# A change to a kernel

A Trainium2 kernel in raw Bass. Each change is traced through the code before it is run; then its result is given, and at the end why.

## The inputs

From the reference program:

~~~python
kernel_name = 'mk_prb_d1_jaxref_r8_a0e742'
~~~

The reference program's inputs, by name, type and shape:

~~~text
L0_attn_X: float32 [8, 256, 128]
L0_attn_W_q: float32 [128, 128]
L0_attn_W_k: float32 [128, 128]
L0_attn_W_v: float32 [128, 128]
L0_attn_b_q: float32 [128]
L0_attn_b_k: float32 [128]
L0_attn_b_v: float32 [128]
L0_ffn_Wqkv: float32 [6, 128, 3072]
L0_ffn_q_scale: float32 [6, 64]
L0_ffn_k_scale: float32 [6, 64]
L0_ffn_Wo: float32 [6, 1024, 128]
L0_ffn_ln_g: float32 [6, 128]
L0_ffn_ln_b: float32 [6, 128]
L0_ffn_W1: float32 [6, 128, 682]
L0_ffn_b1: float32 [6, 682]
L0_ffn_W2: float32 [6, 341, 128]
L0_ffn_b2: float32 [6, 128]
~~~

## The kernel

This version passes the check below. Parts that the changes do not touch are left out, as marked.

~~~python
from contextlib import ExitStack
import concourse.bass as bass
import numpy as np
from concourse import mybir
F32 = mybir.dt.float32
F32R = mybir.dt.float32r
BF16 = mybir.dt.bfloat16
ALU = mybir.AluOpType
ACT = mybir.ActivationFunctionType
AX = mybir.AxisListType
P = 128
SEQS, LEN = 8, 256
TILES = LEN // P
DEPTH, HEADS, DH, WIN = 6, 16, 64, 32
INNER = HEADS * DH
PAIRS = HEADS // 2
HID = int(P * 4 * 2 / 3)
HCH = 3
HLAST = HID - 2 * P
STEPS = DEPTH * SEQS
CH = 512
CHH = CH // DH
QKV = 3 * INNER
WLOADS = 8
MASKED = -1.0e30
FIRST, LAST = 2, STEPS - 2
EPS = 1e-5
def nth(per, n, e):
    value = n * per + e
    if isinstance(value, int):
        return max(0, value)
    assert value.min_val > 0
    return value
def live(n):
    return not isinstance(n, int) or 0 <= n < STEPS
def program(nc, X, Wq, Wk, Wv, bq, bk, bv, Wqkv, q_scale, k_scale, Wo, ln_g, ln_b, W1, b1, W2, b2,
            rot_base, masks, ident_f, out):
    ctx = ExitStack()
    with ctx:
        def sb(name, cols, dt=F32):
            return ctx.enter_context(nc.sbuf_tensor(name, [P, cols], dt))
        def sem(name):
            return ctx.enter_context(nc.semaphore(name))
        ident = sb("ident", P)
# ... lines 45 to 48 left out
        x_tok = sb("x_tok", SEQS * TILES * P)
        acc = sb("acc", SEQS * TILES * P)
# ... lines 51 to 57 left out
        rbase = sb("rbase", 4 * TILES * DH)
        scales = sb("scales", 2 * DEPTH * DH)
        rtab = sb("rtab", DEPTH * 4 * TILES * DH)
        xin = sb("xin", TILES * P)
# ... lines 62 to 91 left out
        ht = sb("ht", TILES * HCH * P)
        aw = sb("aw", 3 * P)
        abq = sb("abq", 2)
        abv = sb("abv", P)
        st0 = sb("st0", SEQS * TILES * 6)
        mv0 = sb("mv0", SEQS * TILES * 2)
        ve0 = sb("ve0", SEQS * TILES)
        rs0 = sb("rs0", SEQS * TILES)
        axin = sb("axin", LEN)
        ax = sb("ax", LEN)
        aq = sb("aq", LEN)
        ak = sb("ak", LEN)
        av = sb("av", LEN)
        am2 = sb("am2", TILES)
        ap_ = sb("ap_", TILES * LEN)
        as2 = sb("as2", TILES)
        ar2 = sb("ar2", TILES)
        apt = sb("apt", TILES * LEN)
        bank = [ctx.enter_context(nc.psum_tensor(f"bank{i}", [P, CH], F32)) for i in range(8)]
        pQ = bank[0:2]
        pT, pS, pP, pO, pF, pG = bank[2:8]
        pH = (pG, pF)
        pV = (pG, pG, pS, pO)
        s_const = sem("s_const")
        s_x = sem("s_x")
        s_w = sem("s_w")
        s_zero = sem("s_zero")
        s_rbase = sem("s_rbase")
        s_xready = sem("s_xready")
        s_xin = sem("s_xin")
        s_xt = sem("s_xt")
# ... lines 123 to 172 left out
        s_l0 = sem("s_l0")
        s_l0p = sem("s_l0p")
        s_a = {k: sem("s_a_" + k) for k in ("xin", "t", "x", "qkv", "q", "k", "v", "s", "max", "neg", "exp",
                                            "rec", "pt", "pte", "o", "done")}
        s_fin = sem("s_fin")
        s_out = sem("s_out")
        def layer(n):
            return n // SEQS
        def par(n):
            return (n // SEQS) % 2
        def tokens(t, n, T, k=1):
            return t[:, bass.ds((n % SEQS) * (TILES * P) + T * P, k * P)]
        def heads(a):
            return a.rearrange("p (h c) -> p h c", c=DH)
        def table(n, kind, T, half=None):
            off = layer(n) * (4 * TILES * DH) + (kind * TILES + T) * DH
            w = DH
            if half is not None:
                off, w = off + half * (DH // 2), DH // 2
            return rtab[:, bass.ds(off, w)].unsqueeze(1).to_broadcast([P, CHH, w])
        def over(a, k, w):
            return a.unsqueeze(2).to_broadcast([P, k, w])
        qz5 = qz[:, :].rearrange("p (a w h q) -> p a w h q", a=PAIRS, w=8, h=2)
        kt3 = kt[:, :].rearrange("p (a t) -> p a t", a=PAIRS)
        pz4 = pz[:, :].rearrange("p (b a s c) -> p b a s c", b=2, a=PAIRS, s=2)
        pz5 = pz[:, :].rearrange("p (b a s h q) -> p b a s h q", b=2, a=PAIRS, s=2, h=2)
        ot6 = ot[:, :].rearrange("p (a t s l q) -> p a t s l q", a=PAIRS, t=TILES, s=2, l=2)
        block = ctx.enter_context(nc.Block())
        def chunk_of(i):
            return i * CH, (i if i < 4 else None)
        @block.sync
        def _(sp):
            sp.dma_start(acc[:, :].rearrange("p (s t c) -> p s t c", s=SEQS, t=TILES),
                         X.rearrange("s (t p) c -> p s t c", p=P)).then_inc(s_x, 16)
            for dst, src in ((ident[:, :], ident_f), (maskf[:, :], masks),
                             (rbase[:, :], rot_base),
                             (aw[:, 0:P], Wq), (aw[:, P:2 * P], Wk), (aw[:, 2 * P:3 * P], Wv),
                             (abq[:, 0:1], bq.rearrange("(p a) -> p a", a=1)),
                             (abq[:, 1:2], bk.rearrange("(p a) -> p a", a=1)),
                             (abv[:, :], bv.partition_broadcast(P)),
                             (scales[:, 0:DEPTH * DH], q_scale.rearrange("l c -> (l c)").partition_broadcast(P)),
                             (scales[:, DEPTH * DH:], k_scale.rearrange("l c -> (l c)").partition_broadcast(P)),
                             ):
                sp.dma_start(dst, src).then_inc(s_const, 16)
            for dst, src in ((gain, ln_g), (shift, ln_b)):
                sp.dma_start(dst[:, :], src.rearrange("l c -> c l"), allow_slow_non_contiguous=True)\
                  .then_inc(s_const, 16)
            def weights(l):
                p = l % 2
                sp.dma_start(w_qkv[:, bass.ds(p * QKV, QKV)], Wqkv[bass.ds(l * P, P), :]).then_inc(s_w, 16)
                sp.dma_start(w_o[:, bass.ds(p * PAIRS * P, PAIRS * P)].rearrange("p (a c) -> p a c", a=PAIRS),
                             Wo[bass.ds(l * INNER, INNER), :].rearrange("(a p) c -> p a c", p=P)).then_inc(s_w, 16)
                sp.dma_start(w_1[:, bass.ds(p * 2 * HID, 2 * HID)], W1[bass.ds(l * P, P), :]).then_inc(s_w, 16)
                for j in range(HCH):
                    rows = P if j < 2 else HLAST
                    sp.dma_start(w_2[0:rows, bass.ds(p * HCH * P + j * P, P)],
                                 W2[bass.ds(l * HID + j * P, rows), :]).then_inc(s_w, 16)
                sp.dma_start(w_2[HLAST:HLAST + 1, bass.ds(p * HCH * P + 2 * P, P)], b2[bass.ds(l, 1), :])\
                  .then_inc(s_w, 16)
                sp.dma_start(b_1[:, bass.ds(p * 2 * HID, 2 * HID)],
                             b1[bass.ds(l, 1), :].to_broadcast([P, 2 * HID])).then_inc(s_w, 16)
            weights(0)
            weights(1)
            def copy_v(n):
                sp.wait_ge(s_v, nth(4, n, 3))
                sp.dma_start(vb[WIN:P, 0:INNER], v[0:P - WIN, 0:INNER]).then_inc(s_vb0, 16)
                sp.wait_ge(s_ot, nth(4, n, 0))
                if isinstance(n, int) and n == 0:
                    sp.wait_ge(s_v, 4)
                sp.dma_start(vb[0:WIN, INNER:], v[P - WIN:P, 0:INNER]).then_inc(s_vb1, 16)
                sp.dma_start(vb[WIN:P, INNER:], v[0:P - WIN, INNER:]).then_inc(s_vb1, 16)
# ... lines 244 to 247 left out
            for l in range(1, DEPTH):
                for n in range(l * SEQS, l * SEQS + 3):
                    copy_v(n)
                if l < DEPTH - 1:
                    sp.wait_ge(s_xready, l * SEQS + SEQS)
                    weights(l + 1)
                with sp.Fori(l * SEQS + 3, (l + 1) * SEQS) as n:
                    copy_v(n)
            sp.wait_ge(s_fin, 1)
            sp.dma_start(out.rearrange("s (t p) c -> p s t c", p=P),
                         acc[:, :].rearrange("p (s t c) -> p s t c", s=SEQS, t=TILES)).then_inc(s_out, 16)
            sp.wait_ge(s_out, 16)
        NCONST = 13
        @block.gpsimd
        def _(pool):
            g = nc.gpsimd
            g.memset(minus_half[:, :], -0.5)
            g.memset(eps[:, :], EPS)
            g.memset(qz[:, :], 0.0)
            g.memset(kt[:, :], 0.0)
            g.memset(xs[:, :], 0.0)
            g.memset(xf[:, :], 0.0).then_inc(s_zero, 1)
            pool.wait_ge(s_l0, 2 * SEQS * TILES)
            g.tensor_scalar(ve0[:, :].unsqueeze(2), mv0[:, :].rearrange("p (k a) -> p k a", a=2)[:, :, 1:2],
                            EPS, 1.0, ALU.add, ALU.mult).then_inc(s_l0p, 1)
            pool.wait_ge(s_l0p, 1)
            g.tensor_tensor(rs0[:, :], ve0[:, :], minus_half[:, 0:SEQS * TILES], ALU.pow).then_inc(s_l0p, 1)
            def add(n, T, m):
                i = 4 * T + m
                pool.wait_ge(s_rot, nth(8, n, i + 1))
                pool.wait_ge(s_qt, nth(8, n - 1, 4 * T + 4))
                b = (m % 2) * CH
                g.tensor_tensor(rot[:, i * CH:(i + 1) * CH], t1[:, b:b + CH], t2[:, b:b + CH], ALU.add)\
                 .then_inc(s_add, 1)
            def norms(n, T, k):
                w = slice((2 * T + k) * HEADS, (2 * T + k + 1) * HEADS)
                pool.wait_ge(s_n2c, nth(4, n, 2 * T + k + 1))
                if k:
                    pool.wait_ge(s_ksc, nth(4, n - 1, 2 * T + 2))
                g.tensor_tensor(rnorm[:, w], n2c[:, w], minus_half[:, :], ALU.pow).then_inc(s_rn, 1)
            def scale_q(n, T, m):
                pool.wait_ge(s_add, nth(8, n, 4 * T + m + 1))
                pool.wait_ge(s_rn, nth(4, n, 2 * T + 1))
                c = heads(rot[:, (4 * T + m) * CH:(4 * T + m + 1) * CH])
                r = rnorm[:, T * 2 * HEADS + m * CHH:T * 2 * HEADS + (m + 1) * CHH]
                g.tensor_tensor(c, c, over(r, CHH, DH), ALU.mult).then_inc(s_qsc, 1)
            def divide(n, u):
                pool.wait_ge(s_rec, nth(4, n, u + 1))
                e = heads(es[:, (u % 2) * CH:(u % 2 + 1) * CH])
                g.tensor_tensor(e, e, over(r8[:, (u % 2) * PAIRS:(u % 2 + 1) * PAIRS], PAIRS, DH), ALU.mult)\
                 .then_inc(s_p, 1)
            def rstd_(n):
                pool.wait_ge(s_mv, nth(2, n, 2))
                g.tensor_tensor(ve[:, :].unsqueeze(2), mv[:, :].rearrange("p (k a) -> p k a", a=2)[:, :, 1:2],
                                eps[:, :].unsqueeze(2), ALU.add).then_inc(s_ve, 1)
                pool.wait_ge(s_ve, nth(1, n, 1))
                g.tensor_tensor(rstd[:, :], ve[:, :], minus_half[:, 0:TILES], ALU.pow).then_inc(s_rstd, 1)
            def iteration(n):
# ... lines 306 to 323 left out
                if live(nx):
                    scale_q(nx, 0, 1)
                    add(nx, 0, 3)
                    norms(nx, 0, 1)
                if live(n):
                    divide(n, 2)
                if live(nx):
                    add(nx, 1, 0)
                    add(nx, 1, 1)
                    norms(nx, 1, 0)
                if live(n):
                    divide(n, 3)
                if live(nx):
                    add(nx, 1, 2)
                    scale_q(nx, 1, 0)
                    scale_q(nx, 1, 1)
            for n in range(-1, FIRST):
                iteration(n)
            with pool.Fori(FIRST, LAST) as n:
                iteration(n)
            for n in range(LAST, STEPS + 2):
                iteration(n)
        @block.scalar
        def _(act):
            a = nc.scalar
            act.wait_ge(s_const, 16 * NCONST)
            act.wait_ge(s_zero, 2)
            def first_attention(s):
                act.wait_ge(s_a["t"], nth(1, s, 1))
                a.activation(ax[:, :], pT[:, 0:LEN], ACT.Copy).then_inc(s_a["x"], 1)
                act.wait_ge(s_a["qkv"], nth(3, s, 1))
                a.activation(aq[:, :], pQ[0][:, 0:LEN], ACT.Identity, bias=abq[:, 0:1]).then_inc(s_a["q"], 1)
                act.wait_ge(s_a["qkv"], nth(3, s, 2))
                a.activation(ak[:, :], pQ[1][:, 0:LEN], ACT.Identity, bias=abq[:, 1:2]).then_inc(s_a["k"], 1)
                act.wait_ge(s_a["neg"], nth(1, s, 1))
                for T in range(TILES):
                    a.activation(ap_[:, T * LEN:(T + 1) * LEN], pS[:, T * LEN:(T + 1) * LEN], ACT.Exp,
                                 scale=float(P) ** -0.5, bias=am2[:, T:T + 1],
                                 accum_out=as2[:, T:T + 1]).then_inc(s_a["exp"], 1)
                act.wait_ge(s_a["pt"], nth(1, s, 1))
                a.activation(apt[:, :], pP[:, :], ACT.Copy).then_inc(s_a["pte"], 1)
            first_attention(0)
            with act.Fori(1, SEQS) as s:
                first_attention(s)
            def copy_in(n):
                act.wait_ge(s_xready, nth(1, n, 1))
                act.wait_ge(s_xt, nth(1, n - 1, 1))
                a.activation(xin[:, :], tokens(x_tok, n, 0, TILES), ACT.Copy).then_inc(s_xin, 1)
            def residual(n):
                act.wait_ge(s_mid, nth(2, n, 2))
                a.activation(tokens(x_tok, n, 0, TILES), xm[:, :], ACT.Copy).then_inc(s_res, 1)
            def shifted(n, T):
                act.wait_ge(s_xt, nth(1, n, 1))
                act.wait_ge(s_vp, nth(4, n - 1, 2 * T + 2))
                a.activation(xs[0:64, T * P:(T + 1) * P], pT[0:64, T * P:(T + 1) * P], ACT.Copy).then_inc(s_xs, 1)
                lo = max(1, T * P)
                a.activation(xs[64:P, lo:(T + 1) * P], pT[64:P, lo - 1:(T + 1) * P - 1], ACT.Copy)\
                 .then_inc(s_xs, 1)
            def square(n, T, m):
                i = 4 * T + m
                act.wait_ge(s_qk, nth(8, n, i + 1))
                act.wait_ge(s_n2, nth(8, n, i - 1))
                a.activation(sq[:, (m % 2) * CH:(m % 2 + 1) * CH], pQ[m % 2][:, :], ACT.Square).then_inc(s_sq, 1)
            def copy_v(n, T, c):
                act.wait_ge(s_vp, nth(4, n, 2 * T + c + 1))
                act.wait_ge(s_av, nth(4, n - 1, 2 * T + 1))
                act.wait_ge(s_vb1, nth(32, n - 1, 32))
                if T == 0:
                    act.wait_ge(s_vb0, nth(16, n - 1, 16))
                a.activation(v[:, T * INNER + c * CH:T * INNER + (c + 1) * CH], pV[2 * T + c][:, :], ACT.Copy)\
                 .then_inc(s_v, 1)
            def take_qk(n, T, g):
                act.wait_ge(s_qt, nth(8, n, 4 * T + g + 1))
                act.wait_ge(s_s, nth(4, n - 1, 2 if T == 0 and g < 2 else 4))
                pr = slice(4 * (g % 2), 4 * (g % 2) + 4)
                src = pT[:, :].rearrange("p (a w q) -> p a w q", a=4, w=4)
                if g < 2:
                    for h in range(2):
                        r = slice(64 * h, 64 * h + 64)
                        a.activation(qz5[r, pr, 4 * T:4 * T + 4, h, :], src[r], ACT.Copy).then_inc(s_qte, 1)
                else:
                    a.activation(kt3[:, pr, WIN + T * P:WIN + (T + 1) * P],
                                 pT[:, :].rearrange("p (a t) -> p a t", a=4), ACT.Copy).then_inc(s_qte, 1)
            def exps(n, u):
                act.wait_ge(s_sub, nth(4, n, u + 1))
                act.wait_ge(s_pt, nth(4, n, u - 1))
                a.activation(es[:, (u % 2) * CH:(u % 2 + 1) * CH], pS[:, :], ACT.Exp, scale=8.0)\
                 .then_inc(s_exp, 1)
            def take_p(n, u):
                act.wait_ge(s_pt, nth(4, n, u + 1))
                act.wait_ge(s_av, nth(4, n, u - 1))
                src = pP[:, :].rearrange("p (a s c) -> p a s c", a=4, s=2)
                for odd in range(2):
                    for s in range(2):
                        a.activation(pz4[64 * s:64 * s + 64, u % 2, odd::2, s, :],
                                     src[64 * odd:64 * odd + 64, :, s, :], ACT.Copy).then_inc(s_pte, 1)
            def take_o(n, u):
                T, al = u // 2, 1 - u % 2
                act.wait_ge(s_av, nth(4, n, u + 1))
                act.wait_ge(s_wo, nth(2, n - 1, T + 1))
                a.activation(ot6[:, :, T, :, al, :], pO[:, :].rearrange("p (a s q) -> p a s q", a=PAIRS, s=2),
                             ACT.Copy).then_inc(s_ot, 1)
            def shifted_f(n):
                act.wait_ge(s_f1, nth(1, n, 1))
                a.activation(xf[0:64, :], pF[0:64, 0:LEN], ACT.Copy).then_inc(s_xf, 1)
                a.activation(xf[64:P, 1:LEN], pF[64:P, 0:LEN - 1], ACT.Copy).then_inc(s_xf, 1)
            def gelu(n):
                act.wait_ge(s_gt, nth(2, n, 2))
                a.activation(gt[:, :], gt[:, :], ACT.Gelu).then_inc(s_gg, 1)
            def take_h(n):
                act.wait_ge(s_f5, nth(1, n, 1))
                for T in range(TILES):
                    o = T * HCH * P
                    a.activation(ht[:, o:o + 2 * P], pH[T][:, 0:2 * P], ACT.Copy).then_inc(s_ht, 1)
                    a.activation(ht[0:HLAST, o + 2 * P:o + 3 * P], pH[T][0:HLAST, 2 * P:3 * P], ACT.Copy)\
                     .then_inc(s_ht, 1)
# ... lines 440 to 512 left out
            for n in range(-1, FIRST):
                iteration(n)
            with act.Fori(FIRST, LAST) as n:
                iteration(n)
            for n in range(LAST, STEPS + 2):
                iteration(n)
        @block.vector
        def _(dve):
            d = nc.vector
            d.memset(vb[:, :], 0.0)
            d.memset(pz[:, :], 0.0)
            d.memset(ht[:, :], 1.0)
            dve.wait_ge(s_const, 16 * NCONST)
            d.tensor_copy(identh[:, :], ident[:, :])
            d.tensor_copy(identr[:, :], ident[:, :])
            d.tensor_copy(mask[:, :], maskf[:, :]).then_inc(s_zero, 1)
            dve.wait_ge(s_x, 16)
            def stats0(k):
                d.bn_stats(st0[:, bass.ds(k * 6, 6)], acc[:, bass.ds(k * P, P)]).then_inc(s_l0, 1)
                dve.wait_ge(s_l0, nth(2, k, 1))
                d.bn_aggr(mv0[:, bass.ds(k * 2, 2)], st0[:, bass.ds(k * 6, 6)]).then_inc(s_l0, 1)
                dve.wait_ge(s_l0, nth(2, k, 2))
            def norm0(k):
                d.tensor_scalar(x_tok[:, bass.ds(k * P, P)], acc[:, bass.ds(k * P, P)], mv0[:, bass.ds(2 * k, 1)],
                                rs0[:, bass.ds(k, 1)], ALU.subtract, ALU.mult)
            for k in range(SEQS * TILES):
                stats0(k)
            dve.wait_ge(s_const, 16 * NCONST)
            rt = rtab[:, :].rearrange("p (l k t c) -> p l k t c", l=DEPTH, k=4, t=TILES)
            rb = rbase[:, :].rearrange("p (k t c) -> p k t c", k=4, t=TILES)
            sc = scales[:, :].rearrange("p (z l c) -> p z l c", z=2, l=DEPTH)
            HD = DH // 2
            for z in range(2):
                for T in range(TILES):
                    d.tensor_tensor(rt[:, :, 2 * z, T, :], sc[:, z],
                                    rb[:, 2 * z, T, :].unsqueeze(1).to_broadcast([P, DEPTH, DH]), ALU.mult)
                    for h in range(2):
                        last = d.tensor_tensor(
                            rt[:, :, 2 * z + 1, T, h * HD:(h + 1) * HD], sc[:, z, :, (1 - h) * HD:(2 - h) * HD],
                            rb[:, 2 * z + 1, T, h * HD:(h + 1) * HD].unsqueeze(1).to_broadcast([P, DEPTH, HD]),
                            ALU.mult)
            last.then_inc(s_rbase, 1)
            dve.wait_ge(s_rbase, 1)
            dve.wait_ge(s_l0p, 2)
            for s in range(SEQS):
                norm0(2 * s)
                d.tensor_scalar(x_tok[:, (2 * s + 1) * P:(2 * s + 2) * P], acc[:, (2 * s + 1) * P:(2 * s + 2) * P],
                                mv0[:, 4 * s + 2:4 * s + 3], rs0[:, 2 * s + 1:2 * s + 2], ALU.subtract, ALU.mult)\
                 .then_inc(s_xready, 1)
            def first_attention(s):
                dve.wait_ge(s_xready, nth(1, s, 1))
                dve.wait_ge(s_a["t"], nth(1, s - 1, 1))
                d.tensor_copy(axin[:, :], x_tok[:, bass.ds(s * LEN, LEN)]).then_inc(s_a["xin"], 1)
                dve.wait_ge(s_a["qkv"], nth(3, s, 3))
                d.tensor_tensor(av[:, :].rearrange("p (t c) -> p t c", t=TILES),
                                pG[:, 0:LEN].rearrange("p (t c) -> p t c", t=TILES),
                                abv[:, :].unsqueeze(1).to_broadcast([P, TILES, P]), ALU.add).then_inc(s_a["v"], 1)
                dve.wait_ge(s_a["s"], nth(1, s, 1))
                d.tensor_reduce(am2[:, :], pS[:, :].rearrange("p (t k) -> p t k", t=TILES), op=ALU.max, axis=AX.X)\
                 .then_inc(s_a["max"], 1)
                dve.wait_ge(s_a["max"], nth(1, s, 1))
                d.tensor_scalar(am2[:, :], am2[:, :], -float(P) ** -0.5, None, ALU.mult).then_inc(s_a["neg"], 1)
                dve.wait_ge(s_a["exp"], nth(2, s, 2))
                d.reciprocal(ar2[:, :], as2[:, :]).then_inc(s_a["rec"], 1)
                dve.wait_ge(s_a["rec"], nth(1, s, 1))
                dve.wait_ge(s_a["o"], nth(1, s, 1))
                for T in range(TILES):
                    o = acc[:, bass.ds(s * LEN + T * P, P)]
                    last = d.scalar_tensor_tensor(out=o, in0=pO[:, T * P:(T + 1) * P], scalar=ar2[:, T:T + 1],
                                                  in1=o, op0=ALU.mult, op1=ALU.add)
                last.then_inc(s_a["done"], 1)
            first_attention(0)
            with dve.Fori(1, SEQS) as s:
                first_attention(s)
            def rotate(n, T, m):
                i, kind, b = 4 * T + m, 2 * (m // 2), (m % 2) * CH
                dve.wait_ge(s_sq, nth(8, n, i + 1))
                dve.wait_ge(s_add, nth(8, n, i - 1))
                src = heads(pQ[m % 2][:, :])
                d.tensor_tensor(heads(t1[:, b:b + CH]), src, table(n, kind, T), ALU.mult).then_inc(s_t1, 1)
                o2 = heads(t2[:, b:b + CH])
                d.tensor_tensor(o2[:, :, 0:HD], src[:, :, HD:], table(n, kind + 1, T, 0), ALU.mult)
                d.tensor_tensor(o2[:, :, HD:], src[:, :, 0:HD], table(n, kind + 1, T, 1), ALU.mult)\
                 .then_inc(s_rot, 1)
                d.tensor_reduce(n2[:, T * 2 * HEADS + m * CHH:T * 2 * HEADS + (m + 1) * CHH],
                                heads(sq[:, b:b + CH]), op=ALU.add, axis=AX.X).then_inc(s_n2, 1)
                if m % 2:
                    c = 2 * T + m // 2
                    w = slice(c * HEADS, (c + 1) * HEADS)
                    dve.wait_ge(s_n2, nth(8, n, i + 1))
                    dve.wait_ge(s_rn, nth(4, n - 1, c + 1))
                    d.tensor_scalar(n2c[:, w], n2[:, w], 1e-24, None, ALU.max).then_inc(s_n2c, 1)
            def scale_k(n, T, m):
                dve.wait_ge(s_add, nth(8, n, 4 * T + m + 1))
                dve.wait_ge(s_rn, nth(4, n, 2 * T + 2))
                c = heads(rot[:, (4 * T + m) * CH:(4 * T + m + 1) * CH])
                r = rnorm[:, T * 2 * HEADS + m * CHH:T * 2 * HEADS + (m + 1) * CHH]
                d.tensor_tensor(c, c, over(r, CHH, DH), ALU.mult).then_inc(s_ksc, 1)
            def maxima(n, u):
                dve.wait_ge(s_s, nth(4, n, u + 1))
                d.tensor_reduce(m8[:, (u % 2) * PAIRS:(u % 2 + 1) * PAIRS], heads(pS[:, :]), op=ALU.max, axis=AX.X,
                                negate=True).then_inc(s_max, 1)
            def sums(n, u):
                dve.wait_ge(s_exp, nth(4, n, u + 1))
                e = heads(es[:, (u % 2) * CH:(u % 2 + 1) * CH])
                s_, r_ = (t[:, (u % 2) * PAIRS:(u % 2 + 1) * PAIRS] for t in (s8, r8))
                d.tensor_reduce(s_, e, op=ALU.add, axis=AX.X).then_inc(s_sum, 1)
                dve.wait_ge(s_sum, nth(4, n, u + 1))
                d.reciprocal(r_, s_).then_inc(s_rec, 1)
            def middle(n, T):
                dve.wait_ge(s_wo, nth(2, n, T + 1))
                dve.wait_ge(s_f1, nth(1, n - 1, 1))
                dve.wait_ge(s_res, nth(1, n - 1, 1))
                d.tensor_tensor(xm[:, T * P:(T + 1) * P], pO[:, 0:P], tokens(x_tok, n, T), ALU.add)\
                 .then_inc(s_mid, 1)
            def stats(n):
                dve.wait_ge(s_f2, nth(1, n, 1))
                for T in range(TILES):
                    d.bn_stats(stat[:, T * 6:(T + 1) * 6], pF[:, T * P:(T + 1) * P]).then_inc(s_st, 1)
                dve.wait_ge(s_zero, 2)
                dve.wait_ge(s_st, nth(2, n, 2))
                for T in range(TILES):
                    d.bn_aggr(mv[:, T * 2:(T + 1) * 2], stat[:, T * 6:(T + 1) * 6]).then_inc(s_mv, 1)
            def normalise(n):
                dve.wait_ge(s_rstd, nth(1, n, 1))
                for T in range(TILES):
                    d.tensor_scalar(xn[:, T * P:(T + 1) * P], pF[:, T * P:(T + 1) * P], mv[:, 2 * T:2 * T + 1],
                                    rstd[:, T:T + 1], ALU.subtract, ALU.mult).then_inc(s_xn, 1)
            def affine(n):
                dve.wait_ge(s_f3, nth(1, n, 1))
                d.tensor_scalar(xg[:, :], pF[:, 0:LEN], gain[:, bass.ds(layer(n), 1)],
                                shift[:, bass.ds(layer(n), 1)], ALU.mult, ALU.add).then_inc(s_xg, 1)
            def bias_gate(n):
                dve.wait_ge(s_f4g, nth(1, n, 1))
                for T in range(TILES):
                    d.tensor_tensor(gt[:, T * HID:(T + 1) * HID], pH[T][:, 0:HID],
                                    b_1[:, bass.ds(par(n) * 2 * HID + HID, HID)], ALU.add).then_inc(s_gt, 1)
            def bias_hidden(n):
                dve.wait_ge(s_f4a, nth(1, n, 1))
                for T in range(TILES):
                    d.tensor_tensor(am[:, T * HID:(T + 1) * HID], pH[T][:, 0:HID],
                                    b_1[:, bass.ds(par(n) * 2 * HID, HID)], ALU.add).then_inc(s_am, 1)
            def gated(n):
                dve.wait_ge(s_gg, nth(1, n, 1))
                dve.wait_ge(s_am, nth(2, n, 2))
                d.tensor_tensor(am[:, :], am[:, :], gt[:, :], ALU.mult).then_inc(s_hm, 1)
            def finish(n):
                dve.wait_ge(s_f6, nth(1, n, 1))
                dve.wait_ge(s_res, nth(1, n, 1))
                for T in range(TILES):
                    o = tokens(x_tok, n, T)
                    last = d.tensor_tensor(o, pH[T][:, 0:P], o, ALU.add)
                last.then_inc(s_xready, 1)
            def iteration(n):
                nx, m = n + 1, n - 1
# ... lines 668 to 720 left out
            for n in range(-1, FIRST):
                iteration(n)
            with dve.Fori(FIRST, LAST) as n:
                iteration(n)
            for n in range(LAST, STEPS + 2):
                iteration(n)
            dve.wait_ge(s_xready, STEPS + SEQS)
            d.tensor_tensor(acc[:, :], acc[:, :], x_tok[:, :], ALU.add).then_inc(s_fin, 1)
        @block.tensor
        def _(pe):
            t = nc.tensor
            def mm(o, l, r, start=True, stop=True):
                return t.matmul(o, l, r, start=start, stop=stop, skip_group_check=True)
            pe.wait_ge(s_const, 16 * NCONST)
            pe.wait_ge(s_zero, 2)
            def first_attention(s):
                pe.wait_ge(s_a["xin"], nth(1, s, 1))
                for T in range(TILES):
                    last = t.transpose(pT[:, T * P:(T + 1) * P], axin[:, T * P:(T + 1) * P], ident[:, :])
                last.then_inc(s_a["t"], 1)
                pe.wait_ge(s_a["x"], nth(1, s, 1))
                mm(pQ[0][:, 0:LEN], aw[:, 0:P], ax[:, :]).then_inc(s_a["qkv"], 1)
                mm(pQ[1][:, 0:LEN], aw[:, P:2 * P], ax[:, :]).then_inc(s_a["qkv"], 1)
                for T in range(TILES):
                    last = mm(pG[:, T * P:(T + 1) * P], ax[:, T * P:(T + 1) * P], aw[:, 2 * P:3 * P])
                last.then_inc(s_a["qkv"], 1)
                pe.wait_ge(s_a["q"], nth(1, s, 1))
                pe.wait_ge(s_a["k"], nth(1, s, 1))
                for T in range(TILES):
                    last = mm(pS[:, T * LEN:(T + 1) * LEN], aq[:, T * P:(T + 1) * P], ak[:, :])
                last.then_inc(s_a["s"], 1)
                pe.wait_ge(s_a["exp"], nth(2, s, 2))
                for k in range(TILES):
                    for T in range(TILES):
                        last = t.transpose(pP[:, (k * TILES + T) * P:(k * TILES + T + 1) * P],
                                           ap_[:, T * LEN + k * P:T * LEN + (k + 1) * P], ident[:, :])
                last.then_inc(s_a["pt"], 1)
                pe.wait_ge(s_a["pte"], nth(1, s, 1))
                pe.wait_ge(s_a["v"], nth(1, s, 1))
                pe.wait_ge(s_a["done"], nth(1, s - 1, 1))
                for T in range(TILES):
                    for k in range(TILES):
                        last = mm(pO[:, T * P:(T + 1) * P], apt[:, (k * TILES + T) * P:(k * TILES + T + 1) * P],
                                  av[:, k * P:(k + 1) * P], start=k == 0, stop=k == TILES - 1)
                last.then_inc(s_a["o"], 1)
            first_attention(0)
            with pe.Fori(1, SEQS) as s:
                first_attention(s)
            pe.wait_ge(s_a["done"], SEQS)
            pe.wait_ge(s_w, 2 * 16 * WLOADS)
            def take_in(n):
                pe.wait_ge(s_xin, nth(1, n, 1))
                pe.wait_ge(s_qte, nth(12, n - 1, 6))
                for T in range(TILES):
                    last = t.transpose(pT[:, T * P:(T + 1) * P], xin[:, T * P:(T + 1) * P], ident[:, :])
                last.then_inc(s_xt, 1)
            def project(n, T, i):
                pe.wait_ge(s_xs, nth(4, n, 2 * T + 2))
                if i == 0 and T == 0:
                    pe.wait_ge(s_w, layer(n) * (16 * WLOADS) + 16 * WLOADS)
                pe.wait_ge(s_rot, nth(8, n, 4 * T + i - 1))
                mm(pQ[i % 2][:, :], xs[:, T * P:(T + 1) * P], w_qkv[:, bass.ds(par(n) * QKV + i * CH, CH)])\
                    .then_inc(s_qk, 1)
            def project_v(n, T, c):
                pe.wait_ge(s_xs, nth(4, n, 2 * T + 2))
                if T == 0 and c == 0:
                    pe.wait_ge(s_xready, nth(1, n - 3, SEQS + 1))
                elif T == 0:
                    pe.wait_ge(s_v, nth(4, n, 1))
                elif c == 0:
                    pe.wait_ge(s_exp, nth(4, n - 1, 4))
                else:
                    pe.wait_ge(s_ot, nth(4, n - 1, 3))
                mm(pV[2 * T + c][:, :], xs[:, T * P:(T + 1) * P],
                   w_qkv[:, bass.ds(par(n) * QKV + 2 * INNER + c * CH, CH)]).then_inc(s_vp, 1)
            def turn_qk(n, T, g):
                if g < 2:
# ... lines 798 to 830 left out
            def less_max(n, u):
                pe.wait_ge(s_max, nth(4, n, u + 1))
                mm(pS[:, :], identr[:, :], over(m8[:, (u % 2) * PAIRS:(u % 2 + 1) * PAIRS], PAIRS, 64), start=False)\
                    .then_inc(s_sub, 1)
            def turn_p(n, u):
                pe.wait_ge(s_p, nth(4, n, u + 1))
                pe.wait_ge(s_pte, nth(16, n, 4 * u))
                for k in range(4):
                    c = (u % 2) * CH + k * P
                    last = t.transpose(pP[:, k * P:(k + 1) * P], es[:, c:c + P], ident[:, :])
                last.then_inc(s_pt, 1)
# ... lines 842 to 865 left out
            def project_out(n, T):
                pe.wait_ge(s_ot, nth(4, n, 2 * T + 2))
                for pair in range(PAIRS):
                    last = mm(pO[:, 0:P], ot[:, pair * LEN + T * P:pair * LEN + (T + 1) * P],
                              w_o[:, bass.ds(par(n) * (PAIRS * P) + pair * P, P)],
                              start=pair == 0, stop=pair == PAIRS - 1)
                last.then_inc(s_wo, 1)
            def turn_to_pF(src, signal):
                for T in range(TILES):
                    last = t.transpose(pF[:, T * P:(T + 1) * P], src[:, T * P:(T + 1) * P], ident[:, :])
                last.then_inc(signal, 1)
            def hidden(n, half):
                if half:
                    pe.wait_ge(s_xg, nth(1, n, 1))
                    if live(n + 2):
                        pe.wait_ge(s_v, nth(4, n + 2, 2))
                else:
                    pe.wait_ge(s_gt, nth(2, n, 2))
                for T in range(TILES):
                    last = mm(pH[T][:, 0:HID], xg[:, T * P:(T + 1) * P],
                              w_1[:, bass.ds(par(n) * 2 * HID + half * HID, HID)])
                last.then_inc(s_f4g if half else s_f4a, 1)
            def turn_h(n):
                pe.wait_ge(s_hm, nth(1, n, 1))
                for T in range(TILES):
                    for j in range(HCH):
                        w = P if j < 2 else HLAST
                        c = T * HID + j * P
                        last = t.transpose(pH[T][0:w, j * P:(j + 1) * P], am[:, c:c + w], ident[:, :])
                last.then_inc(s_f5, 1)
            def down(n):
                pe.wait_ge(s_ht, nth(4, n, 4))
                for T in range(TILES):
                    for j in range(HCH):
                        k = P if j < 2 else HLAST + 1
                        c = (T * HCH + j) * P
                        last = mm(pH[T][:, 0:P], ht[0:k, c:c + P],
                                  w_2[0:k, bass.ds(par(n) * (HCH * P) + j * P, P)], start=j == 0, stop=j == HCH - 1)
                last.then_inc(s_f6, 1)
            def iteration(n):
# ... lines 906 to 939 left out
                if live(m):
                    pe.wait_ge(s_mid, nth(2, m, 2))
                    pe.wait_ge(s_xready, nth(1, m - 1, SEQS + 1))
                    turn_to_pF(xm, s_f1)
                if live(n):
# ... lines 945 to 1019 left out
_INS = ["X", "W_q", "W_k", "W_v", "b_q", "b_k", "b_v"]
_FFN = ["Wqkv", "q_scale", "k_scale", "Wo", "ln_g", "ln_b", "W1", "b1", "W2", "b2"]
_FLAT = {"Wqkv": (DEPTH * P, QKV), "Wo": (DEPTH * INNER, P), "W1": (DEPTH * P, 2 * HID), "W2": (DEPTH * HID, P)}
def kernel(**inputs):
# ... lines 1024 to 1034 left out
    args = [nc.dram_tensor(n, a.shape, mybir.dt.from_np(a.dtype), kind="ExternalInput").ap()
            for n, a in arrays.items()]
    out = nc.dram_tensor("out", (SEQS, LEN, P), F32, kind="ExternalOutput").ap()
# ... lines 1038 to 1041 left out
~~~

## The check

Each version is built for the chip and then run in the instruction-level simulator with its race detector on. The run must end, and the outputs must be finite and agree with the reference within bounds. A version can fail by a data race, a semaphore race, a deadlock, NaN or inf, wrong values, a read of memory that it has not written, or a refusal by the build. The simulator fills memory that was never written with NaN and refuses most reads of bytes that still belong to an earlier tile. The race detector takes semaphore waits and drains, with what follows from them, as order. Queue order serves between TensorE's matmuls and transposes, except in the row-tile case below; on another engine it does not order a compute instruction's write after an earlier compute instruction's read, whatever the distance. It also counts as data races, when nothing orders them, two engines on one PSUM bank and 32-partition quadrant, reads included; two matmuls from different row tiles of one tiling mode into one bank and quadrant; and two Pool instructions in which different Q7 cores both read or both write the same 16 partitions, the cores being counted from each operand's start partition. A wait on an engine's compute instruction covers its earlier compute instructions. Most reads of SBUF or PSUM bytes last written under another tensor's name are refused, padding included.

## Change 1, to the kernel above

~~~diff
--- before.py
+++ after.py
@@ -13,6 +13,7 @@
 TILES = LEN // P
 DEPTH, HEADS, DH, WIN = 6, 16, 64, 32
 INNER = HEADS * DH
+HD = DH // 2
 PAIRS = HEADS // 2
 HID = int(P * 4 * 2 / 3)
 HCH = 3
@@ -101,7 +102,7 @@
         ax = sb("ax", LEN)
         aq = sb("aq", LEN)
         ak = sb("ak", LEN)
-        av = sb("av", LEN)
+        av = sb("av", 2 * LEN)
         am2 = sb("am2", TILES)
         ap_ = sb("ap_", TILES * LEN)
         as2 = sb("as2", TILES)
@@ -197,6 +198,8 @@
         pz4 = pz[:, :].rearrange("p (b a s c) -> p b a s c", b=2, a=PAIRS, s=2)
         pz5 = pz[:, :].rearrange("p (b a s h q) -> p b a s h q", b=2, a=PAIRS, s=2, h=2)
         ot6 = ot[:, :].rearrange("p (a t s l q) -> p a t s l q", a=PAIRS, t=TILES, s=2, l=2)
+        def some(s):
+            return not isinstance(s, int) or 0 <= s < SEQS
         block = ctx.enter_context(nc.Block())
         def chunk_of(i):
             return i * CH, (i if i < 4 else None)
@@ -272,6 +275,20 @@
                             EPS, 1.0, ALU.add, ALU.mult).then_inc(s_l0p, 1)
             pool.wait_ge(s_l0p, 1)
             g.tensor_tensor(rs0[:, :], ve0[:, :], minus_half[:, 0:SEQS * TILES], ALU.pow).then_inc(s_l0p, 1)
+            pool.wait_ge(s_const, 16 * NCONST)
+            rt = rtab[:, :].rearrange("p (l k t c) -> p l k t c", l=DEPTH, k=4, t=TILES)
+            rb = rbase[:, :].rearrange("p (k t c) -> p k t c", k=4, t=TILES)
+            sc = scales[:, :].rearrange("p (z l c) -> p z l c", z=2, l=DEPTH)
+            for z in range(2):
+                for T in range(TILES):
+                    g.tensor_tensor(rt[:, :, 2 * z, T, :], sc[:, z],
+                                    rb[:, 2 * z, T, :].unsqueeze(1).to_broadcast([P, DEPTH, DH]), ALU.mult)
+                    for h in range(2):
+                        last = g.tensor_tensor(
+                            rt[:, :, 2 * z + 1, T, h * HD:(h + 1) * HD], sc[:, z, :, (1 - h) * HD:(2 - h) * HD],
+                            rb[:, 2 * z + 1, T, h * HD:(h + 1) * HD].unsqueeze(1).to_broadcast([P, DEPTH, HD]),
+                            ALU.mult)
+            last.then_inc(s_rbase, 1)
             def add(n, T, m):
                 i = 4 * T + m
                 pool.wait_ge(s_rot, nth(8, n, i + 1))
@@ -348,22 +365,42 @@
             a = nc.scalar
             act.wait_ge(s_const, 16 * NCONST)
             act.wait_ge(s_zero, 2)
-            def first_attention(s):
+            def first_copy_p(s):
+                act.wait_ge(s_a["pt"], nth(1, s, 1))
+                act.wait_ge(s_a["o"], nth(1, s - 1, 1))
+                a.activation(apt[:, :], pP[:, :], ACT.Copy).then_inc(s_a["pte"], 1)
+            def first_copy_x(s):
                 act.wait_ge(s_a["t"], nth(1, s, 1))
+                act.wait_ge(s_a["qkv"], nth(3, s - 1, 3))
                 a.activation(ax[:, :], pT[:, 0:LEN], ACT.Copy).then_inc(s_a["x"], 1)
+            def first_bias(s):
                 act.wait_ge(s_a["qkv"], nth(3, s, 1))
+                act.wait_ge(s_a["s"], nth(1, s - 1, 1))
                 a.activation(aq[:, :], pQ[0][:, 0:LEN], ACT.Identity, bias=abq[:, 0:1]).then_inc(s_a["q"], 1)
                 act.wait_ge(s_a["qkv"], nth(3, s, 2))
                 a.activation(ak[:, :], pQ[1][:, 0:LEN], ACT.Identity, bias=abq[:, 1:2]).then_inc(s_a["k"], 1)
+            def first_exps(s):
                 act.wait_ge(s_a["neg"], nth(1, s, 1))
+                act.wait_ge(s_a["pt"], nth(1, s - 1, 1))
+                act.wait_ge(s_a["rec"], nth(1, s - 1, 1))
                 for T in range(TILES):
                     a.activation(ap_[:, T * LEN:(T + 1) * LEN], pS[:, T * LEN:(T + 1) * LEN], ACT.Exp,
                                  scale=float(P) ** -0.5, bias=am2[:, T:T + 1],
                                  accum_out=as2[:, T:T + 1]).then_inc(s_a["exp"], 1)
-                act.wait_ge(s_a["pt"], nth(1, s, 1))
-                a.activation(apt[:, :], pP[:, :], ACT.Copy).then_inc(s_a["pte"], 1)
-            first_attention(0)
-            with act.Fori(1, SEQS) as s:
+            def first_attention(s):
+                if some(s - 1):
+                    first_copy_p(s - 1)
+                if some(s + 1):
+                    first_copy_x(s + 1)
+                if some(s):
+                    first_exps(s)
+                if some(s + 1):
+                    first_bias(s + 1)
+            for s in (-1, 0, 1):
+                first_attention(s)
+            with act.Fori(2, SEQS - 1) as s:
+                first_attention(s)
+            for s in (SEQS - 1, SEQS):
                 first_attention(s)
             def copy_in(n):
                 act.wait_ge(s_xready, nth(1, n, 1))
@@ -527,53 +564,35 @@
             d.tensor_copy(identr[:, :], ident[:, :])
             d.tensor_copy(mask[:, :], maskf[:, :]).then_inc(s_zero, 1)
             dve.wait_ge(s_x, 16)
-            def stats0(k):
-                d.bn_stats(st0[:, bass.ds(k * 6, 6)], acc[:, bass.ds(k * P, P)]).then_inc(s_l0, 1)
-                dve.wait_ge(s_l0, nth(2, k, 1))
-                d.bn_aggr(mv0[:, bass.ds(k * 2, 2)], st0[:, bass.ds(k * 6, 6)]).then_inc(s_l0, 1)
-                dve.wait_ge(s_l0, nth(2, k, 2))
-            def norm0(k):
-                d.tensor_scalar(x_tok[:, bass.ds(k * P, P)], acc[:, bass.ds(k * P, P)], mv0[:, bass.ds(2 * k, 1)],
-                                rs0[:, bass.ds(k, 1)], ALU.subtract, ALU.mult)
             for k in range(SEQS * TILES):
-                stats0(k)
-            dve.wait_ge(s_const, 16 * NCONST)
-            rt = rtab[:, :].rearrange("p (l k t c) -> p l k t c", l=DEPTH, k=4, t=TILES)
-            rb = rbase[:, :].rearrange("p (k t c) -> p k t c", k=4, t=TILES)
-            sc = scales[:, :].rearrange("p (z l c) -> p z l c", z=2, l=DEPTH)
-            HD = DH // 2
-            for z in range(2):
-                for T in range(TILES):
-                    d.tensor_tensor(rt[:, :, 2 * z, T, :], sc[:, z],
-                                    rb[:, 2 * z, T, :].unsqueeze(1).to_broadcast([P, DEPTH, DH]), ALU.mult)
-                    for h in range(2):
-                        last = d.tensor_tensor(
-                            rt[:, :, 2 * z + 1, T, h * HD:(h + 1) * HD], sc[:, z, :, (1 - h) * HD:(2 - h) * HD],
-                            rb[:, 2 * z + 1, T, h * HD:(h + 1) * HD].unsqueeze(1).to_broadcast([P, DEPTH, HD]),
-                            ALU.mult)
-            last.then_inc(s_rbase, 1)
-            dve.wait_ge(s_rbase, 1)
+                d.bn_stats(st0[:, k * 6:(k + 1) * 6], acc[:, k * P:(k + 1) * P]).then_inc(s_l0, 1)
+            dve.wait_ge(s_l0, SEQS * TILES)
+            for k in range(SEQS * TILES):
+                d.bn_aggr(mv0[:, k * 2:(k + 1) * 2], st0[:, k * 6:(k + 1) * 6]).then_inc(s_l0, 1)
             dve.wait_ge(s_l0p, 2)
             for s in range(SEQS):
-                norm0(2 * s)
-                d.tensor_scalar(x_tok[:, (2 * s + 1) * P:(2 * s + 2) * P], acc[:, (2 * s + 1) * P:(2 * s + 2) * P],
-                                mv0[:, 4 * s + 2:4 * s + 3], rs0[:, 2 * s + 1:2 * s + 2], ALU.subtract, ALU.mult)\
-                 .then_inc(s_xready, 1)
-            def first_attention(s):
+                for k in range(TILES * s, TILES * (s + 1)):
+                    last = d.tensor_scalar(x_tok[:, k * P:(k + 1) * P], acc[:, k * P:(k + 1) * P],
+                                           mv0[:, 2 * k:2 * k + 1], rs0[:, k:k + 1], ALU.subtract, ALU.mult)
+                last.then_inc(s_xready, 1)
+            def first_take_in(s):
                 dve.wait_ge(s_xready, nth(1, s, 1))
                 dve.wait_ge(s_a["t"], nth(1, s - 1, 1))
                 d.tensor_copy(axin[:, :], x_tok[:, bass.ds(s * LEN, LEN)]).then_inc(s_a["xin"], 1)
-                dve.wait_ge(s_a["qkv"], nth(3, s, 3))
-                d.tensor_tensor(av[:, :].rearrange("p (t c) -> p t c", t=TILES),
-                                pG[:, 0:LEN].rearrange("p (t c) -> p t c", t=TILES),
-                                abv[:, :].unsqueeze(1).to_broadcast([P, TILES, P]), ALU.add).then_inc(s_a["v"], 1)
+            def first_maxima(s):
                 dve.wait_ge(s_a["s"], nth(1, s, 1))
+                dve.wait_ge(s_a["exp"], nth(2, s - 1, 2))
                 d.tensor_reduce(am2[:, :], pS[:, :].rearrange("p (t k) -> p t k", t=TILES), op=ALU.max, axis=AX.X)\
                  .then_inc(s_a["max"], 1)
                 dve.wait_ge(s_a["max"], nth(1, s, 1))
                 d.tensor_scalar(am2[:, :], am2[:, :], -float(P) ** -0.5, None, ALU.mult).then_inc(s_a["neg"], 1)
-                dve.wait_ge(s_a["exp"], nth(2, s, 2))
-                d.reciprocal(ar2[:, :], as2[:, :]).then_inc(s_a["rec"], 1)
+            def first_bias(s):
+                dve.wait_ge(s_a["qkv"], nth(3, s, 3))
+                dve.wait_ge(s_a["o"], nth(1, s - 2, 1))
+                d.tensor_tensor(av[:, bass.ds((s % 2) * LEN, LEN)].rearrange("p (t c) -> p t c", t=TILES),
+                                pG[:, 0:LEN].rearrange("p (t c) -> p t c", t=TILES),
+                                abv[:, :].unsqueeze(1).to_broadcast([P, TILES, P]), ALU.add).then_inc(s_a["v"], 1)
+            def first_add(s):
                 dve.wait_ge(s_a["rec"], nth(1, s, 1))
                 dve.wait_ge(s_a["o"], nth(1, s, 1))
                 for T in range(TILES):
@@ -581,9 +600,28 @@
                     last = d.scalar_tensor_tensor(out=o, in0=pO[:, T * P:(T + 1) * P], scalar=ar2[:, T:T + 1],
                                                   in1=o, op0=ALU.mult, op1=ALU.add)
                 last.then_inc(s_a["done"], 1)
-            first_attention(0)
-            with dve.Fori(1, SEQS) as s:
+            def first_reciprocals(s):
+                dve.wait_ge(s_a["exp"], nth(2, s, 2))
+                dve.wait_ge(s_a["done"], nth(1, s - 1, 1))
+                d.reciprocal(ar2[:, :], as2[:, :]).then_inc(s_a["rec"], 1)
+            def first_attention(s):
+                if some(s):
+                    first_maxima(s)
+                if some(s + 2):
+                    first_take_in(s + 2)
+                if some(s + 1):
+                    first_bias(s + 1)
+                if some(s - 1):
+                    first_add(s - 1)
+                if some(s):
+                    first_reciprocals(s)
+            for s in (-2, -1, 0, 1):
                 first_attention(s)
+            with dve.Fori(2, SEQS - 2) as s:
+                first_attention(s)
+            for s in (SEQS - 2, SEQS - 1, SEQS):
+                first_attention(s)
+            dve.wait_ge(s_rbase, 1)
             def rotate(n, T, m):
                 i, kind, b = 4 * T + m, 2 * (m // 2), (m % 2) * CH
                 dve.wait_ge(s_sq, nth(8, n, i + 1))
@@ -733,38 +771,62 @@
                 return t.matmul(o, l, r, start=start, stop=stop, skip_group_check=True)
             pe.wait_ge(s_const, 16 * NCONST)
             pe.wait_ge(s_zero, 2)
-            def first_attention(s):
-                pe.wait_ge(s_a["xin"], nth(1, s, 1))
-                for T in range(TILES):
-                    last = t.transpose(pT[:, T * P:(T + 1) * P], axin[:, T * P:(T + 1) * P], ident[:, :])
-                last.then_inc(s_a["t"], 1)
-                pe.wait_ge(s_a["x"], nth(1, s, 1))
-                mm(pQ[0][:, 0:LEN], aw[:, 0:P], ax[:, :]).then_inc(s_a["qkv"], 1)
-                mm(pQ[1][:, 0:LEN], aw[:, P:2 * P], ax[:, :]).then_inc(s_a["qkv"], 1)
-                for T in range(TILES):
-                    last = mm(pG[:, T * P:(T + 1) * P], ax[:, T * P:(T + 1) * P], aw[:, 2 * P:3 * P])
-                last.then_inc(s_a["qkv"], 1)
-                pe.wait_ge(s_a["q"], nth(1, s, 1))
-                pe.wait_ge(s_a["k"], nth(1, s, 1))
-                for T in range(TILES):
-                    last = mm(pS[:, T * LEN:(T + 1) * LEN], aq[:, T * P:(T + 1) * P], ak[:, :])
-                last.then_inc(s_a["s"], 1)
+            def first_turn_p(s):
                 pe.wait_ge(s_a["exp"], nth(2, s, 2))
+                pe.wait_ge(s_a["pte"], nth(1, s - 1, 1))
                 for k in range(TILES):
                     for T in range(TILES):
                         last = t.transpose(pP[:, (k * TILES + T) * P:(k * TILES + T + 1) * P],
                                            ap_[:, T * LEN + k * P:T * LEN + (k + 1) * P], ident[:, :])
                 last.then_inc(s_a["pt"], 1)
+            def first_turn_x(s):
+                pe.wait_ge(s_a["xin"], nth(1, s, 1))
+                pe.wait_ge(s_a["x"], nth(1, s - 1, 1))
+                for T in range(TILES):
+                    last = t.transpose(pT[:, T * P:(T + 1) * P], axin[:, T * P:(T + 1) * P], ident[:, :])
+                last.then_inc(s_a["t"], 1)
+            def first_scores(s):
+                pe.wait_ge(s_a["q"], nth(1, s, 1))
+                pe.wait_ge(s_a["k"], nth(1, s, 1))
+                pe.wait_ge(s_a["exp"], nth(2, s - 1, 2))
+                for T in range(TILES):
+                    last = mm(pS[:, T * LEN:(T + 1) * LEN], aq[:, T * P:(T + 1) * P], ak[:, :])
+                last.then_inc(s_a["s"], 1)
+            def first_values(s):
                 pe.wait_ge(s_a["pte"], nth(1, s, 1))
                 pe.wait_ge(s_a["v"], nth(1, s, 1))
                 pe.wait_ge(s_a["done"], nth(1, s - 1, 1))
                 for T in range(TILES):
                     for k in range(TILES):
                         last = mm(pO[:, T * P:(T + 1) * P], apt[:, (k * TILES + T) * P:(k * TILES + T + 1) * P],
-                                  av[:, k * P:(k + 1) * P], start=k == 0, stop=k == TILES - 1)
+                                  av[:, bass.ds((s % 2) * LEN + k * P, P)], start=k == 0, stop=k == TILES - 1)
                 last.then_inc(s_a["o"], 1)
-            first_attention(0)
-            with pe.Fori(1, SEQS) as s:
+            def first_project(s):
+                pe.wait_ge(s_a["x"], nth(1, s, 1))
+                pe.wait_ge(s_a["q"], nth(1, s - 1, 1))
+                pe.wait_ge(s_a["k"], nth(1, s - 1, 1))
+                pe.wait_ge(s_a["v"], nth(1, s - 1, 1))
+                mm(pQ[0][:, 0:LEN], aw[:, 0:P], ax[:, :]).then_inc(s_a["qkv"], 1)
+                mm(pQ[1][:, 0:LEN], aw[:, P:2 * P], ax[:, :]).then_inc(s_a["qkv"], 1)
+                for T in range(TILES):
+                    last = mm(pG[:, T * P:(T + 1) * P], ax[:, T * P:(T + 1) * P], aw[:, 2 * P:3 * P])
+                last.then_inc(s_a["qkv"], 1)
+            def first_attention(s):
+                if some(s - 1):
+                    first_turn_p(s - 1)
+                if some(s + 1):
+                    first_turn_x(s + 1)
+                if some(s):
+                    first_scores(s)
+                if some(s + 1):
+                    first_project(s + 1)
+                if some(s - 1):
+                    first_values(s - 1)
+            for s in (-1, 0, 1):
+                first_attention(s)
+            with pe.Fori(2, SEQS - 1) as s:
+                first_attention(s)
+            for s in (SEQS - 1, SEQS):
                 first_attention(s)
             pe.wait_ge(s_a["done"], SEQS)
             pe.wait_ge(s_w, 2 * 16 * WLOADS)
~~~

### Trace

1. Hunks in order.
 - `HD = DH // 2` becomes a module constant (32).
 - `av` grows from 256 to 512 fp32 columns (+1 KiB per partition).
 - `some(s)` is added.
 - Pool gains the `rtab` build, a wait on `s_const`, and the `s_rbase` increment.
 - ACT's `first_attention` is split into `first_copy_p`, `first_copy_x`, `first_exps` and `first_bias`. They touch apt, ax, ap_/as2, aq/ak and banks pP, pT, pS, pQ.
 - DVE's start-up statistics are batched on `s_l0`. The `rtab` build and `s_rbase` wait leave the front, and the wait reappears after the first attention.
 - DVE's first attention is split and skewed over s-1 to s+2 (axin, am2, av, ar2, acc; pS, pG, pO).
 - PE's first attention is split likewise (pT, pQ, pG, pS, pP, pO).

2. Do the batched statistics keep their order? Sixteen `bn_stats` increments give `s_l0`=16, and DVE waits for `SEQS * TILES` = 16 before any `bn_aggr`. Sixteen more give 32, Pool's threshold `2 * SEQS * TILES`. Pool then makes ve0, waits for `s_l0p`>=1, makes rs0, and DVE waits for `s_l0p`>=2. That chain also covers DVE reading mv0, which replaces the removed per-k waits. Indices for s=7: k=14 and 15 read `mv0[:, 28:29]`, `mv0[:, 30:31]`, `rs0[:, 14:16]`; the old form gave 4*7+2=30 for the second. They match.

3. Is `rtab` complete before `rotate` reads it? Inputs rbase and scales come from the sync DMAs. The tuple has 11 entries plus gain and shift, 13 in all, and Pool waits for 16*13, the full total. The six-layer products are fp32 SBUF tensors starting at partition 0, so Pool touches no PSUM and each Q7 core stays on its own partitions. No Pool instruction in the group reads another's output. The last one increments `s_rbase`, a wait on it covers the earlier ones, and `dve.wait_ge(s_rbase, 1)` precedes `rotate`. The printed reader is `table`, used on DVE only. `HD` in `rotate` now resolves to the module constant, also 32.

4. Are the prologue and epilogue trips complete? DVE runs -2,-1,0,1, then 2..5, then 6,7,8. `take_in` covers 0..7 (s=-2..5), `first_bias` 0..7 (s=-1..6), maxima and reciprocals 0..7, add 0..7 (s=1..8). PE and ACT run -1,0,1, then 2..6, then 7,8. Projection covers 0..7 and values 0..7. Within the loops the `nth` assertion needs positive minima: `nth(1, s-2, 1)` seen by PE `first_values(s-1)` and ACT `first_copy_p(s-1)` is s-1, at least 1. DVE `first_bias(s+1)` waits for s, at least 2. All hold.

5. Can the skewed queues block each other? First trips by hand:
 - DVE take_in(0): xin=1. PE turn_x(0): t=1. DVE take_in(1): xin=2. ACT copy_x(0): x=1. PE project(0): qkv=3. ACT bias(0): q=k=1. DVE bias(0): v=1.
 - PE turn_x(1) needs xin 2, x 1: t=2. ACT copy_x(1) needs t 2, qkv 3: x=2. PE scores(0): s=1; project(1) needs x 2, q, k, v 1: qkv=6.
 - DVE maxima(0): neg=1; take_in(2) needs t 2; bias(1): v=2. ACT exps(0): exp=2; bias(1): q=k=2. DVE rec=1.
 - PE s=1: turn_p(0): pt=1; turn_x(2): t=3; scores(1) needs exp 2: s=2. ACT copy_p(0): pte=1; copy_x(2): x=3. PE project(2): qkv=9; values(0): o=1.
 - DVE s=1: maxima(1): neg=2; take_in(3): xin=4; bias(2): v=3; add(0): done=1; reciprocals(1) waits for exp 4, supplied by exps(1), which needs neg 2, pt 1, rec 1.

6. A middle trip, s=2. PE turn_p(1) needs exp 4, pte 1; turn_x(3) needs xin 4, x 3; scores(2) needs q, k 3, exp 4; project(3) needs x 4, v 3; values(1) needs pte 2, v 2, done 1. DVE `first_bias(3)` needs qkv 12 and o 2. The second comes from values(1), none of whose needs lies after `first_bias(3)`. The wait is satisfiable, and later trips repeat with every count shifted by one sequence.

7. The last trips. PE s=7: turn_p(6) needs exp 14, scores(7) needs q, k 8, values(6) needs done 6. DVE s=7 skips `first_bias(8)`, does add(6) and reciprocals(7) (exp 16, done 7). PE s=8: turn_p(7), values(7) with pte 8, v 8, done 7. DVE s=8: add(7) gives done=8, which releases `pe.wait_ge(s_a["done"], SEQS)`. Nothing remains pending.

8. Reuse of each SBUF buffer for sequence s:
 - axin: t>=s follows the transposes of s-1.
 - ax: qkv>=3s follows all projections of s-1, pG included.
 - aq, ak: the wait s_a["s"]>=s follows scores(s-1).
 - ap_: pt>=s. as2: rec>=s.
 - apt: o>=s.
 - ar2: done>=s, and the reader waits for rec>=s+1.
 - am2: exp>=2s, whose exps waited for neg>=s, so DVE's own in-place scaling is ordered as well.
 - av: slot s%2, o>=s-1, so values(s-2) has finished. Values(3) reads columns 256..511, the half bias(3) wrote; the tensor has 512 columns.

9. Does an engine pair meet in one PSUM bank? pT write waits x>=s; pQ[0], pQ[1], pG writes wait q, k, v>=s; pP waits pte>=s; pO waits done>=s. For pS, scores(s) waits exp>=2s, which implies both ACT and DVE reads of s-1 are over. DVE maxima(s) and ACT exps(s) both read pS, separated by neg>=s+1. ACT reading pQ[0] while PE writes pQ[1] concerns two banks. TensorE completes matmuls in program order, so qkv>=3s+1 signals exactly pQ[0].

10. Same-engine hazards beside the new neighbours. acc is written by add(s) after normalisation read it: `take_in(s)` waited for `s_xready`>=s+1, signalled by the last reader of that sequence. x_tok is read by take_in after the same wait. Rewrites of axin and av on DVE are ordered through t and o.

11. Handover to the main phase. PE has seen x 8 (project(7)), q, k 8 (scores(7)), exp 16 (turn_p(7)), pte 8 and v 8 (values(7)) and done 8, so all the banks are free. ACT may start `copy_in(0)` earlier, but it writes only xin from a finished x_tok.

12. Legality and left-out lines. Dynamic `bass.ds` as a matmul operand already appears with w_qkv; `av[:, bass.ds(...)].rearrange` is a plain split of a contiguous slice. The SBUF total cannot be formed, since the `sb` lines are partly left out; growth is 1 KiB. The bodies of the main `iteration` functions, `scores`, `turn_qk` and values are partly left out, and the diff does not alter them.

13. Weighing. No step ended in a failure. The riskiest new access is DVE writing the second half of av while PE still works on older sequences; `dve.wait_ge(s_a["o"], nth(1, s - 2, 1))` closes it. Remaining doubt lies in unseen space and builder details. The forecast is that the version passes.

Verdict before the run: it passes the check (chance of passing: 91 in 100).

### Result

The version passed the check.

## Why change 1 passed

A near version failed with a data race:

~~~text
RaceCondition: Single-core race (core 0)
WRITE(ar2) without proper synchronization with prior op READ(ar2) which is DVE instruction #67, but this WRITE is only synchronized with DVE instructions through #64.
Prior Instruction I-1681 : DVE TensorScalarPtr wait:S[s_a_o]>=1 out=[dt.float32@acc_set:[[2048, 128], [1, 128]]] in=[dt.float32@bank5_set:[[512, 128], [1, 128]], dt.float32@ar2_set:[[2, 128], [1, 1]], dt.float32@acc_set:[[2048, 128], [1, 128]]] op0=AluOpType.mult reverse0=False op1=AluOpType.add reverse1=False apply_transpose=False is_tensor_scalar_addr=False is_scalar_tensor_tensor=True is_tensor_tensor_scan=False negate_second_output=False 
[cut]
~~~

From that version to this one:

~~~diff
--- before.py
+++ after.py
@@ -603,4 +603,5 @@
             def first_reciprocals(s):
                 dve.wait_ge(s_a["exp"], nth(2, s, 2))
+                dve.wait_ge(s_a["done"], nth(1, s - 1, 1))
                 d.reciprocal(ar2[:, :], as2[:, :]).then_inc(s_a["rec"], 1)
             def first_attention(s):
~~~

The order most at risk is the overwrite of `ar2`. At s=1, DVE queues `first_maxima(1)`, `first_take_in(3)`, `first_bias(2)`, `first_add(0)`, then `first_reciprocals(1)`. The add reads `ar2[:, T:T + 1]` and the reciprocal rewrites all of `ar2`.

The wait for exp>=4 orders only what precedes `first_maxima(1)`'s neg increment, because `first_exps(1)` waited for that. `first_add(0)` now comes after it. In the old loop, `first_attention(s)` ended with the add and the next trip's maxima came later in the queue, so neg, then exp, covered the add.

`dve.wait_ge(s_a["done"], nth(1, s - 1, 1))` restores the order: at s=1 it asks for 1, which the last of `first_add(0)`'s two instructions gives, and that covers the first.

The near version lacks only this line. Its message names the READ of `ar2` by a DVE TensorScalarPtr with `wait:S[s_a_o]>=1`, which is `first_add(0)`; the later WRITE is likely the reciprocal of `first_reciprocals(1)`. The read is #67, the write synchronised only through #64.

The deciding rule comes from the stated check and the message: DVE queue order does not order a write after an earlier read. What the chip does without the wait is not run.

The trace in hindsight. The forecast was right. Step 8 decided it: "ar2: done>=s, and the reader waits for rec>=s+1" closes both directions, though it does not say that the skew is what made the done wait necessary. Step 13 names the second half of `av` as the riskiest access; the near version's run shows the `ar2` rewrite to be a place that fails without its wait. Step 12 noted left-out bodies and a space total that could not be formed; the pass settles those doubts for the build and the simulator, not for the chip.

To carry over. When a loop on VectorE is skewed so that a reader moves behind the instruction whose increment used to cover it, check each single-slot buffer's next write for a wait reached after that reader finishes.
